# A change to a kernel

A Trainium2 kernel in Tile. Each change is traced through the code before it is run; then its result is given, and at the end why.

## The reference

~~~python
import numpy as np
import jax
import jax.numpy as jnp
def _softmax(x, axis=-1):
    return jax.nn.softmax(x, axis=axis)
def _gelu(x):
    return jax.nn.gelu(x, approximate=True)
def _silu(x):
    return jax.nn.silu(x)
def _sigmoid(x):
    return jax.nn.sigmoid(x)
def _layernorm(x, axis=-1, eps=1e-05):
    m = jnp.mean(x, axis=axis, keepdims=True)
    v = jnp.var(x, axis=axis, keepdims=True)
    return (x - m) / jnp.sqrt(v + eps)
def _scatter_add(tgt, idx, src, axis=0):
    return tgt.at[idx].add(src)
def _segment_sum(src, seg, n):
    return jax.ops.segment_sum(src, seg, n)
kernel_name = 'mk_macaron_d1_jaxref_r8_c379bd'
def setup_inputs(seed: int=0):
    np.random.seed(seed)
    _w = jnp.asarray
    def _L0_attn_setup():
        import jax, jax.numpy as jnp
        import numpy as np
        import math
        DIM = 128
        NUM_HEADS = 16
        HEAD_DIM = DIM // NUM_HEADS
        MAX_BIAS = 8.0
        SCALE = HEAD_DIM ** (-0.5)
        def _alibi_slopes(n):
            def pow2(n):
                start = 2.0 ** (-2.0 ** (-(math.log2(n) - 3)))
                return [start * start ** i for i in range(n)]
            if math.log2(n).is_integer():
                return pow2(n)
            c = 2 ** math.floor(math.log2(n))
            return pow2(c) + _alibi_slopes(2 * c)[0::2][:n - c]
        def _rotate_half(t):
            t1, t2 = jnp.split(t, 2, axis=-1)
            return jnp.concatenate([-t2, t1], axis=-1)
        key = jax.random.key(seed)
        k1, k2, k3, k4 = jax.random.split(key, 4)
        B, N, C = (2, 256, DIM)
        x = jax.random.normal(k1, (B, N, C), dtype=jnp.float32)
        qkv_w = jax.random.normal(k2, (3 * C, C), dtype=jnp.float32) * C ** (-0.5)
        proj_w = jax.random.normal(k3, (C, C), dtype=jnp.float32) * C ** (-0.5)
        proj_b = jax.random.normal(k4, (C,), dtype=jnp.float32) * 0.01
        slopes = jnp.asarray(np.array(_alibi_slopes(NUM_HEADS), dtype=np.float32))
        return {'x': x, 'qkv_w': qkv_w, 'proj_w': proj_w, 'proj_b': proj_b, 'slopes': slopes}
    _L0_attn_in = _L0_attn_setup()
    def _L0_ffn_setup():
        import jax, jax.numpy as jnp
        import numpy as np
        D = 128
        F = 352
        E = 8
        TOP_K = 2
        key = jax.random.key(seed)
        ks = jax.random.split(key, 6)
        std = 0.02
        x = jax.random.normal(ks[0], (2, 256, D), dtype=jnp.float32)
        router_w = jax.random.normal(ks[1], (D, E), dtype=jnp.float32) * std
        w1 = jax.random.normal(ks[2], (E, D, F), dtype=jnp.float32) * std
        v1 = jax.random.normal(ks[3], (E, D, F), dtype=jnp.float32) * std
        w2 = jax.random.normal(ks[4], (E, F, D), dtype=jnp.float32) * std
        bias = jnp.zeros((D,), dtype=jnp.float32)
        return {'x': x, 'router_w': router_w, 'w1': w1, 'v1': v1, 'w2': w2, 'bias': bias}
    _L0_ffn_in = _L0_ffn_setup()
    _d = {'L0_attn_x': _L0_attn_in['x'], 'L0_attn_qkv_w': _L0_attn_in['qkv_w'], 'L0_attn_proj_w': _L0_attn_in['proj_w'], 'L0_attn_proj_b': _L0_attn_in['proj_b'], 'L0_attn_slopes': _L0_attn_in['slopes'], 'L0_ffn_router_w': _L0_ffn_in['router_w'], 'L0_ffn_w1': _L0_ffn_in['w1'], 'L0_ffn_v1': _L0_ffn_in['v1'], 'L0_ffn_w2': _L0_ffn_in['w2'], 'L0_ffn_bias': _L0_ffn_in['bias']}
    _x0 = _d['L0_attn_x']
    _d['L0_attn_x'] = jax.random.normal(jax.random.fold_in(jax.random.key(seed), 1), (8, 256, 128), dtype=_x0.dtype)
    del _x0
    return _d
def reference(L0_attn_x, L0_attn_qkv_w, L0_attn_proj_w, L0_attn_proj_b, L0_attn_slopes, L0_ffn_router_w, L0_ffn_w1, L0_ffn_v1, L0_ffn_w2, L0_ffn_bias):
    def _L0_attn_ref(x, qkv_w, proj_w, proj_b, slopes):
        import jax, jax.numpy as jnp
        import numpy as np
        import math
        DIM = 128
        NUM_HEADS = 16
        HEAD_DIM = DIM // NUM_HEADS
        MAX_BIAS = 8.0
        SCALE = HEAD_DIM ** (-0.5)
        def _alibi_slopes(n):
            def pow2(n):
                start = 2.0 ** (-2.0 ** (-(math.log2(n) - 3)))
                return [start * start ** i for i in range(n)]
            if math.log2(n).is_integer():
                return pow2(n)
            c = 2 ** math.floor(math.log2(n))
            return pow2(c) + _alibi_slopes(2 * c)[0::2][:n - c]
        def _rotate_half(t):
            t1, t2 = jnp.split(t, 2, axis=-1)
            return jnp.concatenate([-t2, t1], axis=-1)
        B, N, C = x.shape
        H, D = (NUM_HEADS, HEAD_DIM)
        qkv = (x @ qkv_w.T).reshape(B, N, 3, H, D).transpose(2, 0, 3, 1, 4)
        q, k, v = (qkv[0], qkv[1], qkv[2])
        inv_freq = 1.0 / 10000.0 ** (jnp.arange(0, D, 2, dtype=jnp.float32) / D)
        freqs = jnp.arange(N, dtype=jnp.float32)[:, None] * inv_freq[None, :]
        sin = jnp.tile(jnp.sin(freqs), (1, 2))
        cos = jnp.tile(jnp.cos(freqs), (1, 2))
        q = q * cos + _rotate_half(q) * sin
        k = k * cos + _rotate_half(k) * sin
        attn = jnp.einsum('bhqd,bhkd->bhqk', q, k) * SCALE
        pos = jnp.arange(N, dtype=jnp.float32)
        diff = pos[None, :] - pos[:, None]
        diff = jnp.where(diff > 0, 0.0, diff)
        alibi = diff[None, :, :] * slopes[:, None, None] * MAX_BIAS
        attn = attn + alibi[None]
        w = jax.nn.softmax(attn, axis=-1)
        out = jnp.einsum('bhqk,bhkd->bhqd', w, v)
        out = out.transpose(0, 2, 1, 3).reshape(B, N, C)
        return out @ proj_w.T + proj_b
    def _L0_ffn_ref(x, router_w, w1, v1, w2, bias):
        import jax, jax.numpy as jnp
        import numpy as np
        D = 128
        F = 352
        E = 8
        TOP_K = 2
        B, S, d = x.shape
        xt = x.reshape(B * S, d)
        scores = jax.nn.softmax(xt @ router_w, axis=-1)
        expert_weights, expert_idx = jax.lax.top_k(scores, TOP_K)
        h = jax.nn.gelu(jnp.einsum('td,edf->tef', xt, w1), approximate=False) * jnp.einsum('td,edf->tef', xt, v1)
        y = jnp.einsum('tef,efd->ted', h, w2)
        yk = jnp.take_along_axis(y, expert_idx[:, :, None], axis=1)
        out = jnp.sum(expert_weights[:, :, None] * yk, axis=1) + bias
        return out.reshape(B, S, d)
    x = L0_attn_x
    x = x + 0.5 * _L0_ffn_ref(_layernorm(x, axis=-1), L0_ffn_router_w, L0_ffn_w1, L0_ffn_v1, L0_ffn_w2, L0_ffn_bias)
    x = x + _L0_attn_ref(_layernorm(x, axis=-1), L0_attn_qkv_w, L0_attn_proj_w, L0_attn_proj_b, L0_attn_slopes)
    x = x + 0.5 * _L0_ffn_ref(_layernorm(x, axis=-1), L0_ffn_router_w, L0_ffn_w1, L0_ffn_v1, L0_ffn_w2, L0_ffn_bias)
    return x
_drawn_inputs = setup_inputs
def setup_inputs(seed=0):
    import zlib
    import numpy as np
    out = dict(_drawn_inputs(seed))
    spreads = {'L0_ffn_bias': (0.0, 0.1)}
    factors = {'L0_attn_proj_b': 5.756,
     'L0_ffn_router_w': 8.0,
     'L0_ffn_w1': 8.0,
     'L0_ffn_v1': 8.0,
     'L0_ffn_w2': 8.0}
    for name, (base, spread) in spreads.items():
        noise = np.random.default_rng([zlib.crc32(name.encode()), seed]).standard_normal(out[name].shape)
        drawn = base * np.exp(spread * noise) if base else spread * noise
        out[name] = jnp.asarray(drawn.astype(out[name].dtype))
    for name, factor in factors.items():
        out[name] = (out[name] * factor).astype(out[name].dtype)
    return out
~~~

## The kernel

This version passes the check below. Lines that stand in the diff are not repeated here, as marked.

~~~python
from contextlib import ExitStack
import concourse.bass as bass
import concourse.tile as tile
from concourse import mybir
from concourse.masks import make_identity
from concourse._compat import with_exitstack
F32 = mybir.dt.float32
I32 = mybir.dt.int32
AF = mybir.ActivationFunctionType
ALU = mybir.AluOpType
AX = mybir.AxisListType
P = 128
# ... lines 13 to 26 stand in the diff
    tc: tile.TileContext,
    x: bass.AP,
    qkv_wT: bass.AP,
    proj_wT: bass.AP,
    proj_b: bass.AP,
    slopes: bass.AP,
    router_w: bass.AP,
    w1: bass.AP,
    v1: bass.AP,
    w2: bass.AP,
    bias: bass.AP,
    rope: bass.AP,
    out: bass.AP,
):
    nc = tc.nc
    xf = x.rearrange("b (n p) d -> p (b n) d", p=P)
    of = out.rearrange("b (n p) d -> p (b n) d", p=P)
    const = ctx.enter_context(tc.tile_pool(name="const", bufs=1))
    res = ctx.enter_context(tc.tile_pool(name="res", bufs=1))
    work = ctx.enter_context(tc.tile_pool(name="work", bufs=2))
    PS = bass.MemoryType.PSUM
# ... lines 48 to 53 stand in the diff
        nc.sync.dma_start(t, xf[:, b * TT : (b + 1) * TT, :])
# ... lines 55 to 75 stand in the diff
    nc.sync.dma_start(pwT, proj_wT)
    cs = const.tile([P, 2, 2, 2, HD], F32, name="cs")
    nc.sync.dma_start(cs, rope.rearrange("(n p) a b d -> p n a b d", p=P))
    nc.sync.dma_start(pb, proj_b.partition_broadcast(P))
    nc.sync.dma_start(sl, slopes.partition_broadcast(P))
    ident = const.tile([P, P], F32, name="ident")
    make_identity(nc, ident)
    eps = const.tile([P, 1], F32, name="eps")
    nc.vector.memset(eps, LN_EPS)
    tri = const.tile([P, E, E], F32, name="tri")
    nc.gpsimd.memset(tri, 1.0)
    nc.gpsimd.affine_select(
# ... lines 88 to 93 stand in the diff
        nc.gpsimd.memset(t, 0.0)
        qkpad.append(t)
    vpad = []
    for i in range(3):
        t = const.tile([P, 2, H, 32], F32, tag=f"vp{i}", name=f"vp{i}")
# ... lines 99 to 114 stand in the diff
        for g in gens:
            for _ in g:
                pass
    def ln_stats(xt, tag):
        st = work.tile([P, TT, 6], F32, tag="st", name=f"st_{tag}")
        mv = work.tile([P, TT, 2], F32, tag="mv", name=f"mv_{tag}", bufs=4)
        for t in range(TT):
            nc.vector.bn_stats(st[:, t, :], xt[:, t, :])
            nc.vector.bn_aggr(mv[:, t, :], st[:, t, :])
        rs = work.tile([P, TT], F32, tag="rs", name=f"rs_{tag}", bufs=4)
        nc.scalar.activation(rs, mv[:, :, 1], AF.Sqrt, bias=eps)
        return mv, rs
    def ln_apply(xt, stats, xn, xnT, tag):
        mv, rs = stats
        nc.vector.reciprocal(rs, rs)
        for t in range(TT):
            nc.vector.tensor_scalar(
                xn[:, t, :], xt[:, t, :], mv[:, t, 0:1], rs[:, t : t + 1],
                ALU.subtract, ALU.mult,
            )
        yield
        pt = ps_b.tile([P, TB], F32, tag="B", name=f"lnT_{tag}")
        for t in range(TT):
            nc.tensor.transpose(pt[:, t * P : (t + 1) * P], xn[:, t, :], ident)
# ... lines 139 to 145 stand in the diff
        yield
        mx = work.tile([P, TT], F32, tag="r_mx", name=f"r_mx_{tag}")
        sc = work.tile([P, TT, E], F32, tag="r_sc", name=f"r_sc_{tag}")
        sm = work.tile([P, TT], F32, tag="r_sm", name=f"r_sm_{tag}")
        full = [P, TT, E]
        nc.vector.tensor_reduce(mx, pl, AX.X, ALU.max)
        nc.vector.tensor_tensor(sc, pl, mx.unsqueeze(2).to_broadcast(full), ALU.subtract)
        nc.scalar.activation(sc, sc, AF.Exp)
        yield
        nc.vector.tensor_reduce(sm, sc, AX.X, ALU.add)
        nc.vector.reciprocal(sm, sm)
        nc.vector.tensor_tensor(sc, sc, sm.unsqueeze(2).to_broadcast(full), ALU.mult)
        yield
        quad = [P, TT, E, E]
        other = sc.unsqueeze(2).to_broadcast(quad)
        own = sc.unsqueeze(3).to_broadcast(quad)
        gt = work.tile(quad, F32, tag="r_gt", name=f"r_gt_{tag}")
        eq = work.tile(quad, F32, tag="r_eq", name=f"r_eq_{tag}")
        nc.vector.tensor_tensor(gt, other, own, ALU.is_gt)
        nc.vector.tensor_tensor(eq, other, own, ALU.is_equal)
        nc.vector.tensor_tensor(eq, eq, tri.unsqueeze(1).to_broadcast(quad), ALU.mult)
        yield
# ... lines 168 to 275 stand in the diff
            x1b[b], x1, pb.unsqueeze(1).to_broadcast([P, TT, D]), ALU.add
# ... lines 277 to 283 stand in the diff
        blk, off = s // 2, (s % 2) * SEQ
        qT = work.tile([P, 4, SEQ], F32, tag="qT", name=f"qT_{s}")
        kT = work.tile([P, 4, SEQ], F32, tag="kT", name=f"kT_{s}")
        vs = vpad[s % 3]
        seqs[s] = (qT, kT, vs)
        pads = []
        for t in range(2):
            pq = ps_c.tile([P, 3 * D], F32, tag="C", name=f"qkv_{s}_{t}")
            nc.tensor.matmul(
                pq, an[blk][:, off + t * P : off + (t + 1) * P], qkvT, start=True, stop=True
            )
            yield
            nc.scalar.copy(
                vs[:, t, :, 0:HD], pq[:, 2 * D :].rearrange("p (h d) -> p h d", d=HD)
            )
            qk = pq[:, : 2 * D].rearrange("p (a h d) -> p a h d", a=2, d=HD)
            t1 = work.tile([P, 2, H, HD], F32, tag="t1", name=f"t1_{s}_{t}")
            t2 = work.tile([P, 2, H, HD], F32, tag="t2", name=f"t2_{s}_{t}")
            def tab(i, d0, d1):
                return cs[:, t, i, :, d0:d1].unsqueeze(2).to_broadcast([P, 2, H, d1 - d0])
            h2 = HD // 2
            nc.vector.tensor_tensor(t1, qk, tab(0, 0, HD), ALU.mult)
            nc.vector.tensor_tensor(t2[:, :, :, 0:h2], qk[:, :, :, h2:HD], tab(1, 0, h2), ALU.mult)
            nc.vector.tensor_tensor(t2[:, :, :, h2:HD], qk[:, :, :, 0:h2], tab(1, h2, HD), ALU.mult)
            pad = qkpad[t]
            nc.gpsimd.tensor_tensor(pad[:, :, :, 0:HD], t1, t2, ALU.add)
            pads.append(pad)
            yield
        for a, dst in ((0, qT), (1, kT)):
            for g2 in range(2):
                pt = ps_b.tile([P, 2, SEQ], F32, tag="B", name=f"qkT_{s}_{a}_{g2}")
                for gi in range(2):
                    g = g2 * 2 + gi
                    for t in range(2):
                        nc.tensor.transpose(
                            pt[:, gi, t * P : (t + 1) * P],
                            pads[t][:, a, g * 4 : (g + 1) * 4, :].rearrange("p h d -> p (h d)"),
                            ident,
                        )
                if g2 == 0:
                    nc.scalar.copy(dst[:, 0:2, :], pt)
                else:
                    nc.vector.tensor_copy(dst[:, 2:4, :], pt)
                yield
    def scores(s, g, st):
        qT, kT, _ = seqs[s]
        ps = [
            ps_a.tile([P, 2, SEQ], F32, tag="A", name=f"s_{s}_{g}_{j}") for j in range(4)
        ]
        for qb in range(2):
            for j in range(4):
                r = slice(32 * j, 32 * j + HD)
                nc.tensor.matmul(
                    ps[j][:, qb, :], qT[r, g, qb * P : (qb + 1) * P], kT[r, g, :],
                    start=True, stop=True,
                )
# ... lines 340 to 355 stand in the diff
        return es
    def turn(s, g, es):
        ets = []
        for j in range(4):
            pt = ps_b.tile([P, 2, SEQ], F32, tag="B", name=f"eT_{s}_{g}_{j}")
            for kc in range(2):
                for qb in range(2):
                    nc.tensor.transpose(
                        pt[:, kc, qb * P : (qb + 1) * P],
                        es[j][:, qb, kc * P : (kc + 1) * P], ident,
                    )
            et = work.tile([P, 2, SEQ], F32, tag="et", name=f"et_{s}_{g}_{j}", bufs=8)
            if j % 2:
                nc.scalar.copy(et, pt)
            else:
                nc.vector.tensor_copy(et, pt)
            ets.append(et)
        return ets
    def values(s, g, ets):
        _, _, vs = seqs[s]
        po = ps_c.tile([P, SEQ], F32, tag="C", name=f"o_{s}_{g}")
        for kc in range(2):
            for j in range(4):
                nc.tensor.matmul(
                    po[32 * j : 32 * (j + 1), :], vs[:, kc, 4 * g + j, :], ets[j][:, kc, :],
                    start=(kc == 0), stop=(kc == 1),
                )
        oT = work.tile([P, SEQ], F32, tag="og", name=f"og_{s}_{g}")
        nc.scalar.copy(oT, po)
        return oT
    def normalize(s, g, oT, st):
        if g == 0:
            st["o"] = work.tile([P, 2, D], F32, tag="o", name=f"os_{s}")
        pt = ps_b.tile([P, 2, 4, 32], F32, tag="B", name=f"ogT_{s}_{g}")
        for qb in range(2):
            nc.tensor.transpose(
                pt[:, qb, :, :].rearrange("p j d -> p (j d)"), oT[:, qb * P : (qb + 1) * P], ident
            )
        rs = work.tile([P, 2, 4], F32, tag="ars", name=f"ars_{s}_{g}")
        nc.vector.reciprocal(rs, pt[:, :, :, HD])
        w = 4 * HD
        nc.vector.tensor_tensor(
            st["o"][:, :, g * w : (g + 1) * w].rearrange("p q (j d) -> p q j d", d=HD),
            pt[:, :, :, 0:HD], rs.unsqueeze(3).to_broadcast([P, 2, 4, HD]), ALU.mult,
        )
    x2 = {}
    def att_post(s, st):
        blk, t0 = s // 2, (s % 2) * 2
        if t0 == 0:
            x2[blk] = res.tile([P, TT, D], F32, tag=f"x0_{blk}", name=f"x2_{blk}")
        o = st["o"]
        pt = ps_b.tile([P, SEQ], F32, tag="B", name=f"oT_{s}")
        for qb in range(2):
            nc.tensor.transpose(pt[:, qb * P : (qb + 1) * P], o[:, qb, :], ident)
        oT = work.tile([P, SEQ], F32, tag="oT", name=f"oTs_{s}")
        nc.scalar.copy(oT, pt)
        yield
        pp = ps_c.tile([P, 2, D], F32, tag="C", name=f"pr_{s}")
        for qb in range(2):
            nc.tensor.matmul(
                pp[:, qb, :], oT[:, qb * P : (qb + 1) * P], pwT, start=True, stop=True
            )
        nc.vector.tensor_tensor(
# ... lines 419 to 435 stand in the diff
                side.pop(0)
            if not side:
                return
    steps = [(s, g) for s in range(NB) for g in range(4)]
    st, turned, summed, es = {}, {}, {}, {}
    for n in range(len(steps) + 3):
        nxt = None
        if n < len(steps):
            s, g = steps[n]
# ... lines 445 to 450 stand in the diff
        if n - 3 in summed:
            s, g = steps[n - 3]
            normalize(s, g, summed.pop(n - 3), st[s])
            if g == 3:
                side.append(att_post(s, st[s]))
                if s % 2 == 1:
                    side.append(block_post(s // 2))
        if n - 2 in turned:
            s, g = steps[n - 2]
            summed[n - 2] = values(s, g, turned.pop(n - 2))
        if n - 1 in es:
            s, g = steps[n - 1]
            turned[n - 1] = turn(s, g, es.pop(n - 1))
        advance(4)
        if n < len(steps) and steps[n][1] == 3 and steps[n][0] + 1 < NB:
            run(prep)
# ... lines 467 to 477 stand in the diff
    fr = (np.arange(SEQ, dtype=np.float32)[:, None] * inv[None, :]).astype(np.float64)
    sin, cos = np.sin(fr), np.cos(fr)
    cos = np.concatenate([cos, cos], axis=1)
    sin = np.concatenate([-sin, sin], axis=1)
    scale = HD ** -0.5
    table = np.stack(
        [np.stack([cos * scale, cos], axis=1), np.stack([sin * scale, sin], axis=1)], axis=1
    )
    return np.ascontiguousarray(table.astype(np.float32))
def kernel(**inputs):
    import numpy as np
    import concourse.bacc as bacc
    from concourse.bass_utils import run_bass_kernel_spmd
    nc = bacc.Bacc("TRN2", target_bir_lowering=False, num_devices=1)
    given = {k: np.asarray(v) for k, v in inputs.items()}
    laid = {
        "x": given["L0_attn_x"],
        "qkv_wT": given["L0_attn_qkv_w"].T,
        "proj_wT": given["L0_attn_proj_w"].T,
        "proj_b": given["L0_attn_proj_b"],
        "slopes": given["L0_attn_slopes"],
        "router_w": given["L0_ffn_router_w"],
        "w1": given["L0_ffn_w1"],
        "v1": given["L0_ffn_v1"],
        "w2": given["L0_ffn_w2"],
        "bias": given["L0_ffn_bias"],
        "rope": _rope(),
    }
    arrays, args = {}, []
    for name, a in laid.items():
        a = np.ascontiguousarray(a)
        arrays[f"in_{name}_dram"] = a
        args.append(
            nc.dram_tensor(
                f"in_{name}_dram", a.shape, mybir.dt.from_np(a.dtype), kind="ExternalInput"
            ).ap()
        )
    args.append(nc.dram_tensor("out_0_dram", (NB, SEQ, D), F32, kind="ExternalOutput").ap())
    with tile.TileContext(nc) as tc:
        tile_macaron(tc, *args)
    r = run_bass_kernel_spmd(nc, [arrays], core_ids=[0])
    return r.results[0]["out_0_dram"]
~~~

## The check

Each version is built for the chip and then run in the instruction-level simulator with its race detector on. The run must end, and the outputs must be finite and agree with the reference within bounds. A version can fail by a data race, a semaphore race, a deadlock, NaN or inf, wrong values, a read of memory that it has not written, or a refusal by the build. The simulator fills memory that was never written with NaN and refuses most reads of bytes that still belong to an earlier tile. Tile gives a tile its slot at its first write; tiles of one tag take their slots in the order in which the code first writes them, while other ready work may be reordered; a deadlock over slots is found when the kernel is built. The race detector takes semaphore waits and drains, with what follows from them, as order. Queue order serves between TensorE's matmuls and transposes, except in the row-tile case below; on another engine it does not order a compute instruction's write after an earlier compute instruction's read, whatever the distance. It also counts as data races, when nothing orders them, two engines on one PSUM bank and 32-partition quadrant, reads included; two matmuls from different row tiles of one tiling mode into one bank and quadrant; and two Pool instructions in which different Q7 cores both read or both write the same 16 partitions, the cores being counted from each operand's start partition. A wait on an engine's compute instruction covers its earlier compute instructions. Most reads of SBUF or PSUM bytes last written under another tensor's name are refused, padding included.

## Change 1, to the kernel above

~~~diff
--- before.py
+++ after.py
@@ -13,14 +13,18 @@
 D = 128
 E = 8
 F = 352
-FC = [(0, 128), (128, 128), (256, 96)]
 NB, SEQ = 8, 256
 NBLK = 4
 TT = 4
 TB = TT * P
 H, HD = 16, 8
 LN_EPS = 1e-5
-LAG = 2
+C2 = 118
+WW = 2 * F + 3 * D
+REG = NB * SEQ + P
+NT = (2 * NB * SEQ + E * (P - 1)) // P
+SPARE = NT - 2 * NB * SEQ // P
+ROWS = E * REG + SPARE * P
 @with_exitstack
 def tile_macaron(
     ctx: ExitStack,
@@ -48,6 +52,7 @@
     ps_a = ctx.enter_context(tc.tile_pool(name="ps_a", bufs=4, space=PS))
     ps_b = ctx.enter_context(tc.tile_pool(name="ps_b", bufs=2, space=PS))
     ps_c = ctx.enter_context(tc.tile_pool(name="ps_c", bufs=2, space=PS))
+    dram = ctx.enter_context(tc.tile_pool(name="dram", bufs=1, space=bass.MemoryType.DRAM))
     xs0 = []
     for b in range(NBLK):
         t = res.tile([P, TT, D], F32, tag=f"x0_{b}", name=f"x0_{b}")
@@ -55,21 +60,21 @@
         xs0.append(t)
     rw = const.tile([P, E], F32, name="rw")
     nc.scalar.dma_start(rw, router_w)
-    w1s = const.tile([P, E, F], F32, name="w1s")
-    v1s = const.tile([P, E, F], F32, name="v1s")
-    w2s = const.tile([P, E, len(FC), D], F32, name="w2s")
+    wall = const.tile([P, E, WW], F32, name="wall")
     hb = const.tile([P, D], F32, name="hb")
     pb = const.tile([P, D], F32, name="pb")
     sl = const.tile([P, H], F32, name="sl")
+    nc.gpsimd.memset(wall[:, :, 2 * F + 2 * D :], 0.0)
+    nc.scalar.dma_start(hb, bias.partition_broadcast(P))
     for e in range(E):
-        nc.sync.dma_start(w1s[:, e, :], w1[e])
-        nc.scalar.dma_start(v1s[:, e, :], v1[e])
-        nc.sync.dma_start(
-            w2s[:, e, 0:2, :], w2[e, 0:256, :].rearrange("(c p) d -> p c d", p=P)
-        )
-        nc.scalar.dma_start(w2s[:96, e, 2, :], w2[e, 256:F, :])
-        if e == 0:
-            nc.scalar.dma_start(hb, bias.partition_broadcast(P))
+        nc.sync.dma_start(wall[:, e, 0:F], w1[e])
+        nc.scalar.dma_start(wall[:, e, F : 2 * F], v1[e])
+    for e in range(E):
+        for c in range(3):
+            n = min(C2, F - C2 * c)
+            nc.sync.dma_start(
+                wall[:n, e, 2 * F + c * D : 2 * F + (c + 1) * D], w2[e, C2 * c : C2 * c + n, :]
+            )
     qkvT = const.tile([P, 3 * D], F32, name="qkvT")
     nc.sync.dma_start(qkvT, qkv_wT)
     pwT = const.tile([P, D], F32, name="pwT")
@@ -88,6 +93,36 @@
         out=tri, in_=tri, compare_op=ALU.is_gt, fill=0.0, base=0,
         pattern=[[1, E], [-1, E]], channel_multiplier=0,
     )
+    before = const.tile([P, P], F32, name="before")
+    nc.gpsimd.memset(before, 1.0)
+    nc.gpsimd.affine_select(
+        out=before, in_=before, compare_op=ALU.is_gt, fill=0.0, base=0,
+        pattern=[[1, P]], channel_multiplier=-1,
+    )
+    ones = const.tile([P, P], F32, name="ones")
+    nc.gpsimd.memset(ones, 1.0)
+    def counting(shape, pattern, name):
+        ci = const.tile(shape, I32, name=f"{name}_i")
+        nc.gpsimd.iota(ci, pattern=pattern, base=0, channel_multiplier=0)
+        cf = const.tile(shape, F32, name=name)
+        nc.vector.tensor_copy(cf, ci)
+        return cf
+    regions = counting([P, E], [[REG, E]], "regions")
+    steps128 = counting([P, E, 16], [[0, E], [P, 16]], "steps128")
+    tiles = counting([P, NT, E], [[1, NT], [0, E]], "tiles")
+    upto = const.tile([P, E, E], F32, name="upto")
+    nc.gpsimd.memset(upto, 1.0)
+    nc.gpsimd.affine_select(
+        out=upto, in_=upto, compare_op=ALU.is_ge, fill=0.0, base=0,
+        pattern=[[1, E], [-1, E]], channel_multiplier=0,
+    )
+    zeros = const.tile([P, D], F32, name="zeros")
+    nc.gpsimd.memset(zeros, 0.0)
+    hs = []
+    for i in range(3):
+        t = const.tile([P, 3 * C2], F32, tag=f"h{i}", name=f"h{i}")
+        nc.gpsimd.memset(t[:, F:], 0.0)
+        hs.append(t)
     qkpad = []
     for i in range(2):
         t = const.tile([P, 2, H, 32], F32, tag=f"qkp{i}", name=f"qkp{i}")
@@ -99,16 +134,17 @@
         nc.gpsimd.memset(t, 0.0)
         nc.gpsimd.memset(t[:, :, :, HD : HD + 1], 1.0)
         vpad.append(t)
-    alibi = const.tile([P, H, 2, SEQ], F32, name="alibi")
+    strip = SEQ + P
+    alibi = const.tile([P, H, strip], F32, name="alibi")
     def build_alibi():
-        di = work.tile([P, 2, SEQ], I32, tag="di", name="di", bufs=1)
-        nc.gpsimd.iota(di, pattern=[[-P, 2], [1, SEQ]], base=0, channel_multiplier=-1)
-        df = work.tile([P, 2, SEQ], F32, tag="df", name="df", bufs=1)
+        di = work.tile([P, strip], I32, tag="di", name="di", bufs=1)
+        nc.gpsimd.iota(di, pattern=[[1, strip]], base=-P, channel_multiplier=-1)
+        df = work.tile([P, strip], F32, tag="df", name="df", bufs=1)
         nc.vector.tensor_copy(df, di)
         nc.vector.tensor_scalar(df, df, 0.0, None, ALU.min)
         for h in range(H):
             nc.gpsimd.tensor_scalar(
-                alibi[:, h, :, :], df, sl[:, h : h + 1], 8.0, ALU.mult, ALU.mult
+                alibi[:, h, :], df, sl[:, h : h + 1], 8.0, ALU.mult, ALU.mult
             )
             yield
     def run(*gens):
@@ -139,7 +175,24 @@
         yield
         nc.scalar.copy(xnT, pt)
         yield
-    def route(xnT, wt, tag):
+    class Part:
+        def __init__(self, i):
+            self.i = i
+            self.xs = dram.tile([ROWS, D], F32, tag=f"xs{i}", name=f"xs{i}")
+            self.ys = dram.tile([NT * P, D], F32, tag=f"ys{i}", name=f"ys{i}")
+            self.pick = res.tile([P, NBLK, 2, TT, E], F32, tag="pick", name=f"pick{i}")
+            self.row = res.tile([P, NBLK, 2, TT], I32, tag="row", name=f"row{i}")
+            self.out_row = res.tile([P, NBLK, 2, TT], I32, tag="orow", name=f"orow{i}")
+            apart(
+                nc.scalar.dma_start(
+                    self.xs[E * REG :, :].rearrange("(n p) d -> p n d", p=P),
+                    zeros.unsqueeze(1).to_broadcast([P, SPARE, D]),
+                ),
+                f"xs{i}",
+            )
+            self.next = regions
+            self.table = None
+    def route(part, b, xn, xnT, io, tag):
         pl = ps_c.tile([P, TT, E], F32, tag="C", name=f"rl_{tag}")
         for t in range(TT):
             nc.tensor.matmul(pl[:, t, :], xnT[:, t * P : (t + 1) * P], rw, start=True, stop=True)
@@ -168,108 +221,198 @@
         nc.vector.tensor_tensor(gt, gt, eq, ALU.add)
         rank = work.tile(full, F32, tag="r_rank", name=f"r_rank_{tag}")
         nc.vector.tensor_reduce(rank, gt, AX.X, ALU.add)
-        nc.vector.scalar_tensor_tensor(wt, rank, 1.5, sc, ALU.is_lt, ALU.mult)
-        yield
+        both = work.tile(full, F32, tag="r_both", name=f"r_both_{tag}")
+        nc.vector.tensor_scalar(both, rank, 1.5, None, ALU.is_lt)
+        pick = part.pick[:, b]
+        for k in range(2):
+            nc.vector.tensor_scalar(pick[:, k], rank, float(k), None, ALU.is_equal)
+        yield
+        pp = ps_c.tile([P, 2, TT, E], F32, tag="C", name=f"rp_{tag}")
+        nc.tensor.matmul(pp[:, 0], before, both, start=True, stop=True)
+        nc.tensor.matmul(pp[:, 1], ones, both, start=True, stop=True)
+        upon = work.tile([P, TT + 1, E], F32, tag="r_upon", name=f"r_upon_{tag}", bufs=3)
+        for t in range(TT):
+            nc.vector.tensor_tensor(
+                upon[:, t + 1], part.next if t == 0 else upon[:, t], pp[:, 1, t], ALU.add
+            )
+        row = work.tile(full, F32, tag="r_row", name=f"r_row_{tag}")
+        nc.vector.tensor_tensor(row[:, 0], pp[:, 0, 0], part.next, ALU.add)
+        nc.vector.tensor_tensor(row[:, 1:], pp[:, 0, 1:], upon[:, 1:TT], ALU.add)
+        part.next = upon[:, TT]
+        yield
+        prod = work.tile([P, 2, TT, E], F32, tag="r_prod", name=f"r_prod_{tag}")
+        pair = [P, 2, TT, E]
+        nc.vector.tensor_tensor(prod, pick, row.unsqueeze(1).to_broadcast(pair), ALU.mult)
+        with nc.allow_low_precision("whole numbers below 2**24"):
+            nc.vector.tensor_reduce(part.row[:, b], prod, AX.X, ALU.add)
+        for k in range(2):
+            for t in range(TT):
+                ins = nc.gpsimd.indirect_dma_start(
+                    out=part.xs, in_=xn[:, t, :], in_offset=None,
+                    out_offset=bass.IndirectOffsetOnAxis(ap=part.row[:, b, k, t : t + 1], axis=0),
+                )
+                apart(ins, f"xs{part.i}")
+        yield
+        prod = work.tile([P, 2, TT, E], F32, tag="r_prod", name=f"r_prodw_{tag}")
+        nc.vector.tensor_tensor(prod, pick, sc.unsqueeze(1).to_broadcast(pair), ALU.mult)
+        nc.vector.tensor_reduce(io["wt"], prod, AX.X, ALU.add)
+        yield
+    def apart(ins, group):
+        tc.declare_no_dep(ins.ins, group=group, reason="rows of their own")
+        tc.add_to_no_dep_group(group, ins.ins)
     def ffn_in(i, b):
         return dict(
-            xn=res.tile([P, TT, D], F32, tag=f"xn_{b}", name=f"xn{i}_{b}"),
-            xnT=res.tile([P, TB], F32, tag=f"xnT_{b}", name=f"xnT{i}_{b}"),
-            wt=res.tile([P, TT, E], F32, tag=f"wt_{b}", name=f"wt{i}_{b}"),
+            wt=res.tile([P, 2, TT], F32, tag=f"wt_{b}", name=f"wt{i}_{b}"),
             xb=res.tile([P, TT, D], F32, tag=f"xb_{b}", name=f"xb{i}_{b}"),
         )
-    def ffn_prep(i, b, xt, stats, io):
+    def ffn_prep(part, b, xt, stats, io):
+        i = part.i
         nc.gpsimd.tensor_tensor(
             io["xb"], xt, hb.unsqueeze(1).to_broadcast([P, TT, D]), ALU.add
         )
-        yield from ln_apply(xt, stats, io["xn"], io["xnT"], f"f{i}_{b}")
-        yield from route(io["xnT"], io["wt"], f"f{i}_{b}")
-    def scaled(i, b, e, io):
-        xw = work.tile([P, TT, D], F32, tag="et", name=f"xw{i}_{b}_{e}", bufs=8)
-        nc.gpsimd.tensor_tensor(
-            xw, io["xn"], io["wt"][:, :, e].unsqueeze(2).to_broadcast([P, TT, D]), ALU.mult
-        )
-        yield
-        pt = ps_b.tile([P, TB], F32, tag="B", name=f"xwT{i}_{b}_{e}")
+        xn = res.tile([P, TT, D], F32, tag=f"xn_{b}", name=f"xn{i}_{b}")
+        xnT = work.tile([P, TB], F32, tag="et", name=f"xnT{i}_{b}", bufs=8)
+        yield from ln_apply(xt, stats, xn, xnT, f"f{i}_{b}")
+        yield from route(part, b, xn, xnT, io, f"f{i}_{b}")
+    def make_table(part):
+        i = part.i
+        free = work.tile([P, E], I32, tag="t_free", name=f"t_free{i}")
+        nc.vector.tensor_copy(free, part.next)
+        for e in range(E):
+            r = nc.sync.value_load(free[0:1, e : e + 1], min_val=0, max_val=E * REG - P)
+            apart(nc.sync.dma_start(part.xs[bass.ds(r, P), :], zeros), f"xs{i}")
+        cnt = work.tile([P, E], F32, tag="t_cnt", name=f"t_cnt{i}")
+        nc.vector.tensor_tensor(cnt, part.next, regions, ALU.subtract)
+        more = work.tile([P, E, 16], F32, tag="t_more", name=f"t_more{i}", bufs=1)
+        nc.vector.tensor_tensor(
+            more, cnt.unsqueeze(2).to_broadcast([P, E, 16]), steps128, ALU.is_gt
+        )
+        nt = work.tile([P, E], F32, tag="t_nt", name=f"t_nt{i}")
+        nc.vector.tensor_reduce(nt, more, AX.X, ALU.add)
+        acc = work.tile([P, E, E], F32, tag="t_acc", name=f"t_acc{i}", bufs=1)
+        nc.vector.tensor_tensor(
+            acc, upto, nt.unsqueeze(1).to_broadcast([P, E, E]), ALU.mult
+        )
+        end = work.tile([P, E], F32, tag="t_end", name=f"t_end{i}")
+        nc.vector.tensor_reduce(end, acc, AX.X, ALU.add)
+        past = work.tile([P, NT, E], F32, tag="t_past", name=f"t_past{i}", bufs=1)
+        wide = [P, NT, E]
+        nc.vector.tensor_tensor(past, tiles, end.unsqueeze(1).to_broadcast(wide), ALU.is_ge)
+        eid = work.tile([P, NT], F32, tag="t_eid", name=f"t_eid{i}")
+        nc.vector.tensor_reduce(eid, past, AX.X, ALU.add)
+        nc.vector.tensor_tensor(past, past, nt.unsqueeze(1).to_broadcast(wide), ALU.mult)
+        first = work.tile([P, NT], F32, tag="t_first", name=f"t_first{i}")
+        nc.vector.tensor_reduce(first, past, AX.X, ALU.add)
+        nc.vector.tensor_tensor(first, tiles[:, :, 0], first, ALU.subtract)
+        nc.vector.tensor_scalar(first, first, float(P), None, ALU.mult)
+        table = work.tile([P, 2, NT], I32, tag="table", name=f"table{i}")
+        nc.vector.scalar_tensor_tensor(
+            table[:, 0], eid, float(REG), first, ALU.mult, ALU.add
+        )
+        nc.vector.tensor_scalar(table[:, 1], eid, float(E - 1), float(WW), ALU.min, ALU.mult)
+        part.table = table
+        move = work.tile([P, E], F32, tag="t_move", name=f"t_move{i}")
+        nc.vector.tensor_tensor(move, end, nt, ALU.subtract)
+        nc.vector.scalar_tensor_tensor(
+            move, move, float(P), regions, ALU.mult, ALU.subtract
+        )
+        all_ = [P, NBLK * 2 * TT, E]
+        pick = part.pick.rearrange("p b k t e -> p (b k t) e")
+        nc.vector.tensor_tensor(pick, pick, move.unsqueeze(1).to_broadcast(all_), ALU.mult)
+        by = work.tile([P, NBLK * 2 * TT], F32, tag="t_by", name=f"t_by{i}")
+        nc.vector.tensor_reduce(by, pick, AX.X, ALU.add)
+        nc.vector.tensor_tensor(
+            part.out_row.rearrange("p b k t -> p (b k t)"),
+            part.row.rearrange("p b k t -> p (b k t)"), by, ALU.add,
+        )
+    def ffn(part):
+        i = part.i
+        make_table(part)
+        flat = wall.rearrange("p e w -> p (e w)")
+        xts, hts, ws = {}, {}, {}
+        def load(j):
+            row = nc.sync.value_load(
+                part.table[0:1, 0, j : j + 1], min_val=0, max_val=ROWS - P
+            )
+            xr = work.tile([P, D], F32, tag="xr", name=f"xr{i}_{j}", bufs=6)
+            nc.sync.dma_start(xr, part.xs[bass.ds(row, P), :])
+            return xr
+        xrs = {j: load(j) for j in range(4)}
+        def turn_x(j):
+            pt = ps_b.tile([P, P], F32, tag="B", name=f"xT{i}_{j}")
+            nc.tensor.transpose(pt, xrs.pop(j), ident)
+            xts[j] = work.tile([P, P], F32, tag="xT", name=f"xTs{i}_{j}", bufs=3)
+            nc.scalar.copy(xts[j], pt)
+            ws[j] = nc.tensor.value_load(
+                part.table[0:1, 1, j : j + 1], min_val=0, max_val=(E - 1) * WW
+            )
+        def hidden(j):
+            xT = xts.pop(j)
+            pg = ps_a.tile([P, F], F32, tag="A", name=f"g{i}_{j}")
+            pv = ps_a.tile([P, F], F32, tag="A", name=f"v{i}_{j}")
+            nc.tensor.matmul(pg, xT, flat[:, bass.ds(ws[j], F)], start=True, stop=True)
+            nc.tensor.matmul(pv, xT, flat[:, bass.ds(ws[j] + F, F)], start=True, stop=True)
+            gs = work.tile([P, F], F32, tag="wide", name=f"gs{i}_{j}", bufs=8)
+            nc.scalar.activation(gs, pg, AF.Gelu)
+            nc.vector.tensor_tensor(hs[j % 3][:, :F], gs, pv, ALU.mult)
+        def turn_h(j):
+            pt = ps_b.tile([P, 3, P], F32, tag="B", name=f"hT{i}_{j}")
+            for c in range(3):
+                nc.tensor.transpose(pt[:C2, c, :], hs[j % 3][:, c * C2 : (c + 1) * C2], ident)
+            hts[j] = work.tile([P, 3, P], F32, tag="wide", name=f"hTs{i}_{j}", bufs=8)
+            nc.vector.tensor_copy(hts[j][:C2], pt[:C2])
+        def second(j):
+            py = ps_c.tile([P, D], F32, tag="C", name=f"y{i}_{j}")
+            for c in range(3):
+                nc.tensor.matmul(
+                    py, hts[j][:C2, c, :], flat[:C2, bass.ds(ws[j] + 2 * F + c * D, D)],
+                    start=(c == 0), stop=(c == 2),
+                )
+            yo = work.tile([P, D], F32, tag="yo", name=f"yo{i}_{j}", bufs=4)
+            nc.scalar.activation(yo, py, AF.Copy, scale=0.5)
+            nc.sync.dma_start(part.ys[j * P : (j + 1) * P, :], yo)
+        for j in range(NT + 3):
+            if j + 4 < NT:
+                xrs[j + 4] = load(j + 4)
+            if j < NT:
+                turn_x(j)
+            if 0 <= j - 1 < NT:
+                hidden(j - 1)
+            if 0 <= j - 2 < NT:
+                turn_h(j - 2)
+            if 0 <= j - 3 < NT:
+                second(j - 3)
+    def ffn_sum(part, b, io, to):
+        i = part.i
+        yg = [
+            work.tile([P, TT, D], F32, tag="et", name=f"yg{i}_{b}_{k}", bufs=8) for k in range(2)
+        ]
         for t in range(TT):
-            nc.tensor.transpose(pt[:, t * P : (t + 1) * P], xw[:, t, :], ident)
-        xwT = work.tile([P, TB], F32, tag="et", name=f"xwTs{i}_{b}_{e}", bufs=8)
-        nc.scalar.copy(xwT, pt)
-        yield xwT
-    def ffn(i, ios, post, side):
-        units = [(b, e) for b in range(NBLK) for e in range(E)]
-        ahead = {}
-        def start(n):
-            if n < len(units):
-                b, e = units[n]
-                ahead[n] = scaled(i, b, e, ios[b])
-                next(ahead[n])
-        pend, posts, yts = [], [], {}
-        def second():
-            b, e, c, ht = pend.pop(0)
-            n = FC[c][1]
-            nc.tensor.matmul(
-                yts[b], w2s[:n, e, c, :], ht[:n, :],
-                start=(e == 0 and c == 0), stop=(e == E - 1 and c == len(FC) - 1),
-            )
-            if e == E - 1 and c == len(FC) - 1:
-                posts.append(post(b, yts.pop(b)))
-        start(0)
-        xwT = next(ahead.pop(0))
-        start(1)
-        for n, (b, e) in enumerate(units):
-            io = ios[b]
-            nxt = None
-            if e == 0:
-                yts[b] = ps_c.tile([P, TB], F32, tag="C", name=f"yT{i}_{b}")
-            for c, (f0, fn) in enumerate(FC):
-                pg = ps_a.tile([P, TB], F32, tag="A", name=f"g{i}_{b}_{e}_{c}")
-                pv = ps_a.tile([P, TB], F32, tag="A", name=f"v{i}_{b}_{e}_{c}")
-                nc.tensor.matmul(
-                    pg[:fn, :], w1s[:, e, f0 : f0 + fn], io["xnT"], start=True, stop=True
-                )
-                nc.tensor.matmul(
-                    pv[:fn, :], v1s[:, e, f0 : f0 + fn], xwT, start=True, stop=True
-                )
-                gs = work.tile([P, TB], F32, tag="mid", name=f"gs{i}_{b}_{e}_{c}", bufs=4)
-                nc.scalar.activation(gs[:fn, :], pg[:fn, :], AF.Gelu)
-                ht = work.tile([P, TB], F32, tag="wide", name=f"ht{i}_{b}_{e}_{c}", bufs=8)
-                nc.vector.tensor_tensor(ht[:fn, :], gs[:fn, :], pv[:fn, :], ALU.mult)
-                pend.append((b, e, c, ht))
-                if c == 1 and n + 1 < len(units):
-                    nxt = next(ahead.pop(n + 1))
-                if len(pend) > LAG:
-                    second()
-                for g in list(posts):
-                    if next(g, "end") == "end":
-                        posts.remove(g)
-                side()
-            start(n + 2)
-            xwT = nxt
-        while pend:
-            second()
-        run(*posts)
-    def ffn_sum(i, b, yT, xb, to):
-        ys = work.tile([P, TB], F32, tag="et", name=f"ys{i}_{b}", bufs=8)
-        nc.scalar.activation(ys, yT, AF.Copy, scale=0.5)
-        yield
-        pt = ps_b.tile([P, TT, D], F32, tag="B", name=f"yt{i}_{b}")
+            for k in range(2):
+                nc.gpsimd.indirect_dma_start(
+                    out=yg[k][:, t, :], out_offset=None, in_=part.ys,
+                    in_offset=bass.IndirectOffsetOnAxis(ap=part.out_row[:, b, k, t : t + 1], axis=0),
+                )
+        yield
         for t in range(TT):
-            nc.tensor.transpose(pt[:, t, :], ys[:, t * P : (t + 1) * P], ident)
-        yield
-        nc.vector.tensor_tensor(to, pt, xb, ALU.add)
-        yield
+            for k in range(2):
+                nc.vector.scalar_tensor_tensor(
+                    to[:, t, :], yg[k][:, t, :], io["wt"][:, k, t : t + 1],
+                    io["xb"][:, t, :] if k == 0 else to[:, t, :], ALU.mult, ALU.add,
+                )
+            if t % 2:
+                yield
     ios = [ffn_in(0, b) for b in range(NBLK)]
     nc.vector.tensor_scalar(hb, hb, 0.5, None, ALU.mult)
-    stats = [ln_stats(xs0[b], f"f0_{b}") for b in range(NBLK)]
-    run(ffn_prep(0, 0, xs0[0], stats[0], ios[0]))
-    def beside():
-        for b in range(1, NBLK):
-            yield from ffn_prep(0, b, xs0[b], stats[b], ios[b])
-        yield from build_alibi()
+    part0 = Part(0)
+    for b in range(NBLK):
+        run(ffn_prep(part0, b, xs0[b], ln_stats(xs0[b], f"f0_{b}"), ios[b]))
+    ffn(part0)
+    run(build_alibi())
     x1b, an = {}, {}
-    def post1(b, yT):
+    def post1(b):
         x1 = work.tile([P, TT, D], F32, tag="x1", name=f"x1_{b}")
-        yield from ffn_sum(0, b, yT, ios[b]["xb"], x1)
+        yield from ffn_sum(part0, b, ios[b], x1)
         x1b[b] = res.tile([P, TT, D], F32, tag=f"xb_{b}", name=f"x1b_{b}")
         an[b] = res.tile([P, TB], F32, tag=f"xnT_{b}", name=f"anT_{b}")
         nc.gpsimd.tensor_tensor(
@@ -277,7 +420,7 @@
         )
         st = ln_stats(x1, f"a_{b}")
         yield
-        xn = work.tile([P, TT, D], F32, tag="an", name=f"an_{b}")
+        xn = work.tile([P, TT, D], F32, tag="et", name=f"an_{b}", bufs=8)
         yield from ln_apply(x1, st, xn, an[b], f"a_{b}")
     seqs = {}
     def att_prep(s):
@@ -340,16 +483,15 @@
         es = []
         for j in range(4):
             h = 4 * g + j
-            neg = work.tile([P, 2, SEQ], F32, tag="mid", name=f"neg_{s}_{h}", bufs=4)
             ex = work.tile([P, 2, SEQ], F32, tag="wide", name=f"ex_{s}_{h}", bufs=8)
             for qb in range(2):
                 nc.vector.tensor_tensor_reduce(
-                    out=neg[:, qb, :], in0=ps[j][:, qb, :], in1=alibi[:, h, qb, :],
+                    out=ex[:, qb, :], in0=ps[j][:, qb, :], in1=alibi[:, h, P * (1 - qb) : P * (1 - qb) + SEQ],
                     scale=-1.0, scalar=3.0e38, op0=ALU.add, op1=ALU.min,
                     accum_out=st["least"][:, qb, h : h + 1],
                 )
                 nc.scalar.activation(
-                    ex[:, qb, :], neg[:, qb, :], AF.Exp,
+                    ex[:, qb, :], ex[:, qb, :], AF.Exp,
                     bias=st["least"][:, qb, h : h + 1], scale=-1.0,
                 )
             es.append(ex)
@@ -419,17 +561,15 @@
             x2[blk][:, t0 : t0 + 2, :], pp, x1b[blk][:, t0 : t0 + 2, :], ALU.add
         )
         yield
-    ios2 = []
+    ios2, part1 = [], Part(1)
     def block_post(b):
         st = ln_stats(x2[b], f"f1_{b}")
         ios2.append(ffn_in(1, b))
         yield
-        yield from ffn_prep(1, b, x2[b], st, ios2[b])
-    first = beside()
-    ffn(0, ios, post1, lambda: next(first, None))
-    run(first)
-    run(att_prep(0))
-    side = []
+        yield from ffn_prep(part1, b, x2[b], st, ios2[b])
+    posts = [post1(b) for b in range(NBLK)]
+    run(posts[0], att_prep(0))
+    side = posts[1:]
     def advance(n):
         for _ in range(n):
             while side and next(side[0], "end") == "end":
@@ -445,6 +585,7 @@
             if g == 0:
                 st[s] = dict(least=work.tile([P, 2, H], F32, tag="least", name=f"least_{s}"))
                 if s + 1 < NB:
+                    run(posts[(s + 1) // 2])
                     nxt = att_prep(s + 1)
                     side.insert(0, nxt)
             es[n] = scores(s, g, st[s])
@@ -467,11 +608,11 @@
         if nxt is not None:
             prep = nxt
     run(*side)
-    def post2(b, yT):
+    ffn(part1)
+    for b in range(NBLK):
         y = work.tile([P, TT, D], F32, tag="x1", name=f"y_{b}")
-        yield from ffn_sum(1, b, yT, ios2[b]["xb"], y)
+        run(ffn_sum(part1, b, ios2[b], y))
         nc.sync.dma_start(of[:, b * TT : (b + 1) * TT, :], y)
-    ffn(1, ios2, post2, lambda: None)
 def _rope():
     import numpy as np
     inv = (1.0 / 10000.0 ** (np.arange(0, HD, 2, dtype=np.float32) / np.float32(HD))).astype(np.float32)
~~~

### Trace

1. The diff, in order.
 - Constants: FC and LAG go. C2=118, WW=704+384=1088, REG=2048+128=2176, NT=5112//128=39, SPARE=39-32=7, ROWS=17408+896=18304.
 - A DRAM pool is added. `wall` replaces `w1s`/`v1s`/`w2s`. New constants are `before`, `ones`, `regions`, `steps128`, `tiles`, `upto`, `zeros` and `hs`.
 - `alibi` becomes a strip of 384 columns.
 - `Part` holds xs, ys (DRAM) and pick, row, out_row (res, one slot per tag for both layers). `route` now sorts tokens and scatters them.
 - `make_table`, a tiled `ffn` with register offsets, and a gathering `ffn_sum` replace the dense experts. Tags `mid` and `an` vanish; `et` and `wide` take their users.
 - Scores write `ex` in place; the driver runs posts as side work.

2. Does SBUF still fit? The sum uses 32-byte padding.
 - Const: wall 34816, alibi 24576, vpad 12288, qkpad 8192, hs 3*1440=4320, qkvT 1536, tiles with its integer twin 2496, steps128 pair 1024, regions pair 64. Seven arrays of 512 (hb, pb, pwT, ident, before, ones, zeros) make 3584. cs, tri and upto make 768; sl, rw and eps make 128. Total 93792.
 - Res: four groups of 8192, plus wt 128, pick 1024, row and orow 256, is 34176.
 - Work: `et` 16384, `wide` 16384, qT and kT 16384, x1 4096, r_gt and r_eq 4096, t1 and t2 4096, og, o and oT 6144, xr 3072, di and df 3072, yo 2048, xT 1536, and the small routing, table and statistics tiles 6784. Total 84096.
 - Sum 212064 against about 208 KiB, about 212,800 bytes. It fits by about 750 bytes; the shorter alibi and the lost `mid` pay for it.

3. Are the packed weights wholly written where they are read? Chunks hold 118, 118 and 352-236=116 rows. `second` reads `flat[:C2, ...]`, so rows 116 and 117 of chunk 2 are read; `nc.gpsimd.memset(wall[:, :, 2 * F + 2 * D :], 0.0)` wrote them under the same name before the DMA covers rows 0 to 115. `hs` is read over 354 columns: 352 from the product and two from its memset. `hts[j][:C2]` is copied for exactly the partitions the matmul reads. The widest dynamic read ends at 7*1088+1088=8704, the width of `flat`.

4. Are routed rows unique? `before` keeps 1 where q-p>0, so as lhsT it counts earlier tokens in a column; `ones` gives the column total. `upon[:, 1]` is next plus total 0. `row[:, 1:]` uses `upon[:, 1:TT]`, three columns against three of pp; `upon[:, 0]` is unwritten and unread. Within an expert, each token thus has its own row from e*2176 upward. A token's two picks name different experts. The Trainium skill's requirement that indices be unique within one scatter is met.

5. Do two `start=True` matmuls into the one bank of `pp` harm each other? Per the Trainium skill's PSUM page, the second clears bits, not data, and neither region accumulates afterwards. Their columns are disjoint (0..31 and 32..63), and each VectorE read has only one PSUM input. No harm.

6. Table by hand, with counts 130, 0, 300, ...: nt counts k with cnt>128k, giving 2, 0, 3. `upto` keeps e-e' >= 0, so end=2, 2, 5. Tile 0: eid 0, row 0. Tile 2: past two experts, eid 2, first 2, row 2*2176. Tile 4: row 4352+256. The empty expert is skipped.
 Past the last end, eid=8; at least 32 tiles are used, so the last tile 38 starts at most at 17408+6*128=18176=ROWS-P, the declared maximum. Its weight index is clipped to 7. The tile total never exceeds 39.

7. Is every loaded xs row written? Region e holds cnt rows, and `make_table` writes 128 zero rows from `part.next`, so the rounded-up tile is covered. With cnt=2048 the zero rows end at e*2176+2176, inside the region, and the value maximum 17280 is met exactly. Spare rows are zeroed in `Part.__init__`. No unwritten row reaches `xr`.

8. `apart` removes order among the writers of xs. Is that a race? Scatters, tail zeros and spare zeros touch disjoint actual bytes, by steps 4 and 7. The loads `nc.sync.dma_start(xr, part.xs[bass.ds(row, P), :])` are not put in the group, so their read-after-write dependencies are not declared away. Whether the tracker keeps every unordered group writer for a later reader is not visible. No printed line drops one, though this remains the main risk.

9. ys: all 39 tiles are written in static disjoint slices, and the gathers follow with ordinary tracking. out_row = row + (end-nt)*128 - e*2176, so for the third token of expert 2 above it is 2*128+2=258, inside tile 2. The integers stay far below 2^24, exact in fp32. The int32 reduction stands under `allow_low_precision`.

10. Arithmetic: weights now multiply y rather than the v input, which is linear and equivalent. ys carries 0.5, xb carries x+0.5*bias, and wt is taken before `make_table` overwrites pick. k=0 starts from xb and k=1 adds to `to`. This is the reference sum.

11. Alibi strip: entry c holds min(0, c-128-p). qb=0 starts at 128, giving k-p; qb=1 starts at 0, giving k-128-p. Both ranges end within 384. `ex` is written by VectorE, then ACT replaces it element by element with a tracked dependency.

12. Slots. `xr`: four loads ahead plus one is 5 of 6. `xT` 3, `hs` 3 and `yo` 4 recycle against earlier readers. `wide` in attention: scores(n) adds four while es[n-1] holds four, 8 of 8, and `turn` frees the older four before the next scores. `et`: `values` precedes `turn` in a step, so four are freed before four new ones; side work adds yg, an or xnT whose readers do not need those new tiles.
 pick, row and orow of layer 1 are first written after layer 0's last readers in code. xb_b passes from xb0 to x1b to xb1 in that order. Slot cycles are not found.

13. Driver: `run(posts[0], att_prep(0))` makes an[0] first. At s=1, `run(posts[1])` finishes an[1] even if side had started it; the exhausted generator simply ends in `advance`. block_post follows att_post of the odd sequence, so part.next chains through blocks 0 to 3. Order holds.

14. Engines: Pool touches only SBUF and DRAM, and its added operands start at partition 0. Register offsets feed matmul moving operands and HWDGE loads. `ws[j]` lives from `turn_x(j)` to `second(j)`, about four at once in code order; the register limit is not stated, so hoisting of value loads leaves some doubt.

15. Weighing: indices, coverage, space and slots all close with exact margins. The riskiest access is the dynamic xs load after unordered scatters, closed by the loads staying outside the `apart` group and by the zero tails covering every rounded row. Remaining doubt lies in that tracking, the register supply and the margin of about 750 bytes. The forecast is a pass.

Verdict before the run: it passes the check (chance of passing: 75 in 100).

### Result

The version passed the check. It also gave the right result on a Trainium2 chip.

## Why change 1 passed

A near version produced NaN or inf:

~~~text
NonfiniteError: xs0_202 has 10752 nan elements, 65.625%
~~~

From that version to this one (the hunks that bear on the fault; 6 others are left out):

~~~diff
--- before.py
+++ after.py
@@ -22,7 +22,8 @@
 C2 = 118
 WW = 2 * F + 3 * D
-REG = NB * SEQ
+REG = NB * SEQ + P
 NT = (2 * NB * SEQ + E * (P - 1)) // P
-ROWS = E * REG + NT * P
+SPARE = NT - 2 * NB * SEQ // P
+ROWS = E * REG + SPARE * P
 @with_exitstack
 def tile_macaron(
@@ -116,4 +117,6 @@
         pattern=[[1, E], [-1, E]], channel_multiplier=0,
     )
+    zeros = const.tile([P, D], F32, name="zeros")
+    nc.gpsimd.memset(zeros, 0.0)
     hs = []
     for i in range(3):
@@ -177,5 +180,15 @@
             self.i = i
             self.xs = dram.tile([ROWS, D], F32, tag=f"xs{i}", name=f"xs{i}")
-            self.ys = dram.tile([ROWS, D], F32, tag=f"ys{i}", name=f"ys{i}")
+            self.ys = dram.tile([NT * P, D], F32, tag=f"ys{i}", name=f"ys{i}")
+            self.pick = res.tile([P, NBLK, 2, TT, E], F32, tag="pick", name=f"pick{i}")
+            self.row = res.tile([P, NBLK, 2, TT], I32, tag="row", name=f"row{i}")
+            self.out_row = res.tile([P, NBLK, 2, TT], I32, tag="orow", name=f"orow{i}")
+            apart(
+                nc.scalar.dma_start(
+                    self.xs[E * REG :, :].rearrange("(n p) d -> p n d", p=P),
+                    zeros.unsqueeze(1).to_broadcast([P, SPARE, D]),
+                ),
+                f"xs{i}",
+            )
             self.next = regions
             self.table = None
@@ -265,4 +277,9 @@
     def make_table(part):
         i = part.i
+        free = work.tile([P, E], I32, tag="t_free", name=f"t_free{i}")
+        nc.vector.tensor_copy(free, part.next)
+        for e in range(E):
+            r = nc.sync.value_load(free[0:1, e : e + 1], min_val=0, max_val=E * REG - P)
+            apart(nc.sync.dma_start(part.xs[bass.ds(r, P), :], zeros), f"xs{i}")
         cnt = work.tile([P, E], F32, tag="t_cnt", name=f"t_cnt{i}")
         nc.vector.tensor_tensor(cnt, part.next, regions, ALU.subtract)
~~~

The riskiest place is a partly filled expert tile. `nc.sync.dma_start(xr, part.xs[bass.ds(row, P), :])` always takes 128 rows, while the scatters write only rows that tokens received.

In the passing version `apart(nc.sync.dma_start(part.xs[bass.ds(r, P), :], zeros), f"xs{i}")` writes 128 zero rows from each expert's first free row, so every rounded-up tile is covered. `REG = NB * SEQ + P` keeps that fill inside the region: at a count of 2048 it ends at row 2176 of its region. Tiles past the last expert start at 8·2176 or above, and the highest starts at 18176 = ROWS − P. The fill in `Part.__init__` zeroes those spare rows.

The near version has neither fill. Its message counts 10752 NaN elements, 65.625%. Hence the checked block has 16384 elements, 128×128, and 10752 is 84 whole rows, with 44 valid. That fits one load of a tile that holds 44 tokens; that this load is the checked access is likely, since the message names only `xs0_202`.

The deciding rule comes from the check: memory never written is NaN. What stale DRAM rows would do on a chip in the near version was not run.

The trace in hindsight. Step 7 decided it: it followed the tail zeros to the region's end, with 2176 and 17280 both right, and the spare zeros, which are exactly what the near version lacks. Step 6 supplied the tile bounds: 39 tiles and 18176.

The space sum recounts to 93792 + 34176 + 84096 = 212064, leaving about 750 bytes.

Step 8 left open whether a later load waits for every writer in the `apart` group, which rests on builder code not printed. Step 14 left register supply open. The run settles both for this program, as it does the space margin: it built, met no race, and gave the right result on the chip.

To carry over. When a dense computation becomes fixed 128-row tiles over scattered rows, check that every row a whole-tile load can reach is written, both partial tails and spare tiles, and that the fill stays inside its own region.
